# A change to a kernel

A Trainium2 kernel in raw Bass. Each change is traced through the code before it is run; then its result is given, and at the end why.

## The inputs

From the reference program:

~~~python
kernel_name = 'mk_sandwich_d1_jaxref_r8_8b87e7'
~~~

The reference program's inputs, by name, type and shape:

~~~text
L0_attn_hidden_states: float32 [2, 512, 512]
L0_attn_Wq_a: float32 [512, 192]
L0_attn_q_a_ln_w: float32 [192]
L0_attn_Wq_b: float32 [192, 6144]
L0_attn_Wkv_a: float32 [512, 128]
L0_attn_kv_a_ln_w: float32 [64]
L0_attn_Wkv_b: float32 [64, 8192]
L0_attn_Wo: float32 [4096, 512]
L0_ffn_w1q: float32 [1376, 128]
L0_ffn_a1: float32 [2, 512]
L0_ffn_b1: float32 [1376, 2]
L0_ffn_w3q: float32 [1376, 128]
L0_ffn_a3: float32 [2, 512]
L0_ffn_b3: float32 [1376, 2]
L0_ffn_w2q: float32 [512, 344]
L0_ffn_a2: float32 [2, 1376]
L0_ffn_b2: float32 [512, 2]
~~~

## The kernel

This version passes the check below. Parts that the changes do not touch are left out, as marked.

~~~python
import concourse.bass as bass
from concourse import mybir
import numpy as np
F32 = mybir.dt.float32
F32R = mybir.dt.float32r
ALU = mybir.AluOpType
ACT = mybir.ActivationFunctionType
AX = mybir.AxisListType
P = 128
BATCH, SEQ, D = 2, 512, 512
TOK = BATCH * SEQ
TB = TOK // P
QB = SEQ // P
DC = D // P
H, PAIRS = 32, 16
RQ, RKV = 192, 64
NOPE, ROPE, VD = 128, 64, 128
HR = ROPE // 2
LAT = RQ + RKV + ROPE
SCALE = float(NOPE + ROPE) ** -0.5
LN_EPS, RMS_EPS = 1e-5, 1e-6
BIG = 3.0e38
XB = 5
YB = (0, 1, 4)
TQ = (XB, 4)
UNITS = 2 * QB
PU = BATCH * UNITS
HID, RANK = 1376, 2
FOLD = 4
W2C = HID // FOLD
RT = (W2C + P - 1) // P
RROWS = [min(P, W2C - P * r) for r in range(RT)]
SQ_COLS = 2 * 2 * P + 2 * RKV + 2 * 2 * ROPE
SV_COLS = 2 * RKV + 2 * D
LORA_SCALE = 0.5
CST_BYTES = 4 * (3 * SEQ + 8)
# ... lines 37 to 39 left out
    def __init__(self, nc, start, end):
        self.nc, self.at, self.end = nc, start, end
    def take(self, name, shape, dt=F32):
        t = self.nc.alloc_sbuf_tensor_at(name, shape, dt, offset=self.at)
        self.at += (4 * int(np.prod(shape[1:])) + 31) // 32 * 32
        assert self.at <= self.end, (name, self.at, self.end)
        return t
def build(nc, x_d, wa_d, lnw_d, cst_d, kcs_d, sq_d, sv_d, w13_d, bs_d, a13_d, a2_d, w2_d, b2_d, out_d):
    wvo_d = nc.dram_tensor("wvo_scratch", [PAIRS, P, D], F32, kind="Internal").ap()
# ... lines 49 to 71 left out
    sv = att.take("sv", [P, SV_COLS])
    qt_hi = att.take("qt_hi", [P, BATCH, 2, SEQ], F32R)
    qt_lo = att.take("qt_lo", [P, BATCH, 2, SEQ], F32R)
    small = att.take("small", [P, 64])
    qrot = att.take("qrot", [P, 2, SEQ])
    qswp = att.take("qswp", [P, 2, SEQ])
    ss = att.take("ss", [P, 2, SEQ])
# ... lines 79 to 139 left out
    wd_lo = ff3.take("wd_lo", [P, RT, D], F32R)
    z2 = ff3.take("z2", [P, 2, D])
    yo = ff3.take("yo", [P, 2, D])
    st3 = ff3.take("st3", [P, 2, 16])
    bank = [nc.alloc_psum_tensor(f"bank{i}", [P, 512], F32) for i in range(8)]
    def slot(q):
        return (15, 14, 13, 12, 11, 10, 5, 4, 3, 2, 9, 8, 7, 6, 1, 0)[q]
    def product(t):
        return t % 2 if t else 6
    def sems(phase, words):
        return Semaphores((n, nc.alloc_semaphore(f"{phase}_{n}")) for n in words.split())
    f = sems("first", """eps_set table_set stats_made_raw ident_zero ident_made wa_in lnw_in cst_in kcs_in stats_made std_made rstd_made xn_made
        x_turned xt_hi_made xt_split wa_hi_made wa_split lat_made squares_summed std_rms_made rstd_rms_made
        qn_made krot_parts kvn_made qk_turned qk_hi_made qk_split""")
    x_in = [nc.alloc_semaphore(f"x_in{t}") for t in range(TB)]
    a = sems("attention", """s_seen rinv_seen sq_in sv_in wq_made wq_hi_made wq_split q_made q_rotated pe_added qt_hi_made qt_split
        s_made s_masked exp_made p_turned p_moved o_made rinv_made rb_made r_made r_moved o_scaled
        wvo_made wvo_moved wvo_out""")
    c = sems("projection", """rstd2_made xn2_made wv_in0 wv_in1 wv_in2 wv_copied wv_hi_made wv_split o_hi_made o_split o_used x1_in w13_in bs_in a13_in
        dve_step std1_made z_made std2_made fold_made dots_raw dots_made o_lo_made lt_zero y_turned xt2_moved lp_hi_made lp_split""")
    g = sems("forward", """wd_in b2_in a2_in w_hi_made w_split xf_hi_made xf_split bs_hi_made bs_split bs_fixed wd_hi_made wd_split
        gate_made up_made silu_made gu_made la_made fold_added fs_hi_made fs_split l2_hi_made l2_split
        b2_hi_made b2_lo_made b2_split y_made moments_raw moments_made std_made rstd_made shift_made z_made out_made
        out_sent0 out_sent1""")
    xb = x_d.rearrange("b (t p) d -> (b t) p d", p=P)
    ob = out_d.rearrange("b (t p) d -> (b t) p d", p=P)
    block = nc.Block()
    with block:
        @block.sync
        def _(sp):
            sp.dma_start(xa[:, 0, :], xb[0]).then_inc(x_in[0], 16)
            sp.dma_start(wa[:, :, :], wa_d).then_inc(f.wa_in, 16)
            for t in range(1, 4):
                sp.dma_start(xa[:, t, :], xb[t]).then_inc(x_in[t], 16)
            sp.dma_start(lnw[:, :], lnw_d).then_inc(f.lnw_in, 16)
            sp.dma_start(kcs[:, :, :, :], kcs_d).then_inc(f.kcs_in, 16)
            sp.dma_start(sq[:, :], sq_d[0]).then_inc(a.sq_in, 16)
            for t in range(4, TB):
                sp.dma_start(xa[:, t, :], xb[t]).then_inc(x_in[t], 16)
            sp.dma_start(cst[:, :], cst_d).then_inc(f.cst_in, 16)
            sp.dma_start(sv[:, :], sv_d[0]).then_inc(a.sv_in, 16)
            with nc.sync.Fori(0, PAIRS - 1) as p:
                sp.wait_ge(a.wq_split, p + 1)
                sp.dma_start(sq[:, :], sq_d[bass.ds(p + 1, 1)].rearrange("a p n -> p (a n)")).then_inc(a.sq_in, 16)
                sp.wait_ge(a.wvo_made, p + 1)
                sp.dma_start(sv[:, :], sv_d[bass.ds(p + 1, 1)].rearrange("a p n -> p (a n)")).then_inc(a.sv_in, 16)
                sp.wait_ge(a.wvo_moved, p + 1)
                sp.dma_start(wvo_d[bass.ds(p, 1)].rearrange("a p n -> p (a n)"), vs[:, :]).then_inc(a.wvo_out, 16)
            sp.wait_ge(a.q_made, 4 * PAIRS)
            for k in range(PAIRS // 2):
                if k == 4:
                    sp.wait_ge(a.wvo_moved, PAIRS)
                    sp.dma_start(wvo_d[PAIRS - 1], vs[:, :]).then_inc(a.wvo_out, 16)
                if k >= 3:
                    sp.wait_ge(c.wv_split, 2 * (k - 2))
                if k == PAIRS // 2 - 1:
                    sp.wait_ge(a.wvo_out, 16 * PAIRS)
                sp.dma_start(wv_raw[:, k % 3, :, :], wvo_d[2 * k:2 * k + 2].rearrange("a p n -> p a n"))\
                  .then_inc((c.wv_in0, c.wv_in1, c.wv_in2)[k % 3], 16)
            sp.wait_ge(a.o_scaled, 2 * PAIRS)
            sp.dma_start(x1[:, :, :], xb.rearrange("t p d -> p t d")).then_inc(c.x1_in, 16)
            sp.wait_ge(c.wv_split, PAIRS)
            sp.dma_start(a13[:, :, :], a13_d).then_inc(c.a13_in, 16)
            sp.dma_start(w13[:, :, :], w13_d).then_inc(c.w13_in, 16)
            sp.dma_start(bs[:, :], bs_d).then_inc(c.bs_in, 16)
            sp.wait_ge(c.o_used, 2 * TB)
            sp.dma_start(a2[:, :, :, :], a2_d).then_inc(g.a2_in, 16)
            sp.dma_start(b2[:, :], b2_d).then_inc(g.b2_in, 16)
            sp.wait_ge(c.dots_made, TB)
            sp.dma_start(wd[:, :, :], w2_d).then_inc(g.wd_in, 16)
            for t in range(TB):
                sp.wait_ge(g.out_made, t + 1)
                sp.dma_start(ob[t], yo[:, t % 2, :]).then_inc((g.out_sent0, g.out_sent1)[t % 2], 16)
            for sent in (g.out_sent0, g.out_sent1):
                sp.wait_ge(sent, 16 * (TB // 2))
        @block.gpsimd
        def _(pool):
            nc.gpsimd.memset(ident[:, :], 0.0).then_inc(f.ident_zero, 1)
            pool.wait_ge(f.ident_zero, 1)
            nc.gpsimd.affine_select(out=ident[:, :], in_=ident[:, :], compare_op=ALU.not_equal, fill=1.0,
                                    base=0, pattern=[[-1, P]], channel_multiplier=1).then_inc(f.ident_made, 1)
            for k in range(DC):
                pool.wait_ge(f.wa_hi_made, k + 1)
                nc.gpsimd.tensor_tensor(wa_lo[:, k, :], wa[:, k, :], wa_hi[:, k, :].bitcast(F32), ALU.subtract)\
                  .then_inc(f.wa_split, 1)
            def add_rotated(gi, h, spread_before=None):
                if spread_before is not None:
                    pool.wait_ge(a.rb_made, spread_before)
                pool.wait_ge(a.q_rotated, gi + 1)
                nc.gpsimd.tensor_tensor(qrot[RKV:P, h, :], qrot[RKV:P, h, :], qswp[RKV:P, h, :], ALU.add)\
                  .then_inc(a.pe_added, 1)
            def spread(m, added, first=False):
                pool.wait_ge(a.pe_added, added)
                pool.wait_ge(a.rinv_made, m + 1)
                if not first:
                    pool.wait_ge(a.r_made, m)
                pool.sem_inc(a.rinv_seen, 1)
                nc.gpsimd.tensor_copy(rb[:, :, :, :],
                                      rinv.rearrange("p (h i) -> p i h", h=2).unsqueeze(3).to_broadcast([P, QB, 2, RKV]))\
                  .then_inc(a.rb_made, 1)
            def body(p, first=False, last=False):
                for h in range(2):
                    add_rotated(4 * p + 2 + h, h, 2 * p if h == 0 and not first else None)
                spread(2 * p, 4 * p + 4, first)
                if not last:
                    for h in range(2):
                        add_rotated(4 * p + 4 + h, h, 2 * p + 1 if h == 0 else None)
                spread(2 * p + 1, 4 * p + (4 if last else 6))
            for h in range(2):
                add_rotated(h, h)
            body(0, first=True)
            with nc.gpsimd.Fori(1, PAIRS - 1) as p:
                body(p)
            body(PAIRS - 1, last=True)
            for t in range(1, TB):
                for hh in (1,) if t == 1 else (0, 1):
                    pool.wait_ge(c.o_hi_made, 2 * t + hh + 1)
                    nc.gpsimd.tensor_tensor(o_s[:, hh, 1, :, :], ot[:, t, 8 * hh:8 * hh + 8, :],
                                            o_s[:, hh, 0, :, :].bitcast(F32), ALU.subtract).then_inc(c.o_lo_made, 1)
            for hf in range(2):
                for r in range(RT):
                    n = RROWS[r]
                    for k in range(1, FOLD):
                        pool.wait_ge(g.gu_made, 12 * hf + 4 * r + k + 1)
                        if (hf, r, k) != (0, 0, 1):
                            pool.wait_ge(g.fold_added, 3 * (3 * hf + r) + k - 1)
                        at = lambda q: (12 * hf + 4 * r + q) % 8
                        nc.gpsimd.tensor_tensor(fs[0:n, hf, r, :], gu[0:n, at(0), :] if k == 1 else fs[0:n, hf, r, :],
                                                gu[0:n, at(k), :], ALU.add).then_inc(g.fold_added, 1)
        @block.scalar
        def _(act):
            def lat_view(t):
                return bank[2 + t % 2]
            def weights_hi(w, first=False):
                act.wait_ge(a.wq_made, w + 1)
                if not first:
                    act.wait_ge(a.q_made, 4 * w)
                pv = bank[XB][:, 0:4 * RKV].rearrange("p (k h n) -> p k h n", k=2, h=2)
                rv = sq[:, SQ_COLS - 4 * ROPE:SQ_COLS].rearrange("p (k h n) -> p k h n", k=2, h=2)
                nc.scalar.activation(w1_hi[:, :, 0:RKV], pv[:, 0], ACT.Copy)
                nc.scalar.activation(w1_hi[:, :, RKV:P], rv[:, 0], ACT.Copy)
                nc.scalar.activation(w2[:, :, 0:RKV], pv[:, 1], ACT.Copy)
                nc.scalar.activation(w2[:, :, RKV:P], rv[:, 1], ACT.Copy).then_inc(a.wq_hi_made, 1)
            def query_hi(gi, b, h, s_done=None):
                act.wait_ge(a.pe_added, gi + 1)
                if s_done is not None:
                    act.wait_ge(a.s_made, s_done)
                nc.scalar.activation(qt_hi[:, b, h, :], qrot[:, h, :], ACT.Copy).then_inc(a.qt_hi_made, 1)
            def exponent(U, k, s_first=False, old=None):
                n = P * (k % QB + 1)
                act.wait_ge(a.s_masked, U + 1)
                if not s_first:
                    act.wait_ge(a.p_turned, U - 3)
                if old is not None:
                    act.wait_ge(a.rinv_made, old)
                nc.scalar.activation(pr[:, k % 4, 0:n], ss[:, k % 2, 0:n], ACT.Exp, bias=negmax[:, k % 8:k % 8 + 1],
                                     scale=-1.0, accum_out=rsum[:, k:k + 1]).then_inc(a.exp_made, 1)
            def move_p(U, k, old=None):
                i, h, b = k % QB, k // QB % 2, k // UNITS
                act.wait_ge(a.p_turned, U + 1)
                if old is not None:
                    act.wait_ge(a.o_made, old)
                nc.scalar.activation(pt[:, b, h, 0:i + 1, i * P:(i + 1) * P],
                                     bank[2 + k % 2][:, 0:(i + 1) * P].rearrange("p (j q) -> p j q", q=P),
                                     ACT.Copy).then_inc(a.p_moved, 1)
            def move_r(m, first=False):
                act.wait_ge(a.r_made, m + 1)
                if not first:
                    act.wait_ge(a.o_scaled, m)
                nc.scalar.activation(rsb[:, :], bank[XB][:, :], ACT.Copy).then_inc(a.r_moved, 1)
            def split_weights(q):
                act.wait_ge((c.wv_in0, c.wv_in1, c.wv_in2)[q // 2 % 3], 16 * (q // 6 + 1))
                nc.scalar.activation(wv[:, slot(q), 0, :], wv_raw[:, q // 2 % 3, q % 2, :], ACT.Copy)\
                  .then_inc(c.wv_hi_made, 1)
            def split_output(t, hh):
                if t:
                    act.wait_ge(c.o_used, 2 * t + hh - 1)
                if hh:
                    act.wait_ge(a.o_scaled, 2 * PAIRS - (1 if t < QB else 0))
                nc.scalar.activation(o_s[:, hh, 0, :, :], ot[:, t, 8 * hh:8 * hh + 8, :], ACT.Copy)\
                  .then_inc(c.o_hi_made, 1)
            def lora_hi(u):
                act.wait_ge(c.y_turned, u + 1)
                nc.scalar.activation(lg[0:96, u * P:(u + 1) * P], bank[4][0:96, 0:P], ACT.Copy,
                                     scale=cst[0:96, 3 * SEQ:3 * SEQ + 1])
                nc.scalar.activation(lu[0:96, u * P:(u + 1) * P], bank[4][0:96, 0:P], ACT.Copy,
                                     scale=cst[0:96, 3 * SEQ + 1:3 * SEQ + 2]).then_inc(c.lp_hi_made, 1)
            def second_deviation(u):
                act.wait_ge(c.dve_step, 7 * u + 7)
                nc.scalar.activation(st2[:, 8:9], st2[:, 7:8], ACT.Sqrt, bias=eps_ln).then_inc(c.std2_made, 1)
            def move_turned(u):
                act.wait_ge(c.y_turned, u + 1)
                nc.scalar.activation(xft[:, u * P:(u + 1) * P], bank[4][:, P:2 * P], ACT.Copy).then_inc(c.xt2_moved, 1)
            def body(p, first=False, last=False):
                for k in range(PU):
                    if last and k == 6:
                        split_output(0, 0)
                    if last and k in (13, 14):
                        if k == 13:
                            act.wait_ge(a.o_made, 2 * PAIRS - 1)
                        split_weights(k - 7)
                    move_p(PU * p + k, k, 2 * p - 1 + k // UNITS if k % UNITS == 0 and not first else None)
                    n = k + 2
                    if n < PU:
                        exponent(PU * p + n, n, first and n < 4, 2 * p if n == UNITS and not first else None)
                    elif not last:
                        exponent(PU * p + n, n - PU, False, 2 * p + 1 if n == PU else None)
                    if k == (3 if first else 1) and not last:
                        weights_hi(p + 1)
                    if k in (2, 4):
                        h = (k - 2) // 2
                        query_hi(4 * p + 2 + h, 1, h, None if first else PU * (p - 1) + UNITS + QB * (h + 1))
                    if k in (10, 12) and not last:
                        h = (k - 10) // 2
                        query_hi(4 * p + 4 + h, 0, h, PU * p + QB * (h + 1))
                    if k == 5 and not first:
                        move_r(2 * p - 1)
                    if k == 12:
                        move_r(2 * p, first)
                    if k == 9:
                        act.wait_ge(a.wvo_made, p + 1)
                        if not first:
                            act.wait_ge(a.wvo_out, 16 * p)
                        nc.scalar.activation(vs[:, :], bank[XB][:, :], ACT.Copy).then_inc(a.wvo_moved, 1)
            act.wait_ge(f.eps_set, 1)
            nc.scalar.activation(eps[:, 2:3], eps_ln, ACT.Sqrt).then_inc(f.table_set, 1)
            def deviation(t):
                act.wait_ge(f.stats_made, t + 1)
                nc.scalar.activation(st1[:, t, 8:9], st1[:, t, 7:8], ACT.Sqrt, bias=eps_ln).then_inc(f.std_made, 1)
# ... lines 369 to 431 left out
                    if u:
                        act.wait_ge(c.dots_made, u)
                    nc.scalar.activation(xn2[:, :], bank[product(u)][:, :], ACT.Identity, scale=st2[:, 9:10],
                                         bias=st2[:, 10:11]).then_inc(c.z_made, 1)
                if t + 1 < TB:
                    split_output(t + 1, 0)
                if 0 <= t - 1 < TB - 1:
                    second_deviation(t - 1)
                if 2 <= t < TB:
                    move_turned(t - 2)
                    lora_hi(t - 2)
                if t == 4:
                    act.wait_ge(c.o_used, 6)
                    act.wait_ge(c.o_lo_made, 3)
                    act.wait_ge(c.w13_in, 16)
                if t in (4, 5):
                    nc.scalar.activation(w13_hi[:, t - 4, :], w13[:, t - 4, :], ACT.Copy).then_inc(g.w_hi_made, 1)
                if t == 6:
                    act.wait_ge(c.o_lo_made, 7)
                    act.wait_ge(c.bs_in, 16)
                    nc.scalar.activation(bs_s[:, :], bs[:, :], ACT.Copy).then_inc(g.bs_hi_made, 1)
                    act.wait_ge(c.xt2_moved, QB)
                    nc.scalar.activation(xf_hi[:, 0:SEQ], xft[:, 0:SEQ], ACT.Copy).then_inc(g.xf_hi_made, 1)
            def down_hi(hf, r):
                n = RROWS[r]
                act.wait_ge(g.fold_added, 3 * (3 * hf + r + 1))
                nc.scalar.activation(fs_hi[0:n, hf, r, :], fs[0:n, hf, r, :], ACT.Copy).then_inc(g.fs_hi_made, 1)
            def lora_down_hi(hf):
                act.wait_ge(g.la_made, RT * (hf + 1))
                nc.scalar.activation(l2[:, hf, :], bank[3][:, :], ACT.Copy, scale=LORA_SCALE).then_inc(g.l2_hi_made, 1)
            for hf in range(2):
                for n in range(12):
                    G, rows = 12 * hf + n, RROWS[n // FOLD]
                    act.wait_ge(g.gate_made, G + 1)
                    if G >= 2:
                        act.wait_ge(g.gu_made, G - 1)
                    nc.scalar.activation(sg[0:rows, G % 2, :], bank[5 + G % 2][0:rows, :], ACT.Silu)\
                      .then_inc(g.silu_made, 1)
                    if G == 1:
                        second_deviation(TB - 1)
                    if G == 3:
                        move_turned(TB - 2)
                        lora_hi(TB - 2)
                    if G == 9:
                        move_turned(TB - 1)
                        lora_hi(TB - 1)
                        act.wait_ge(c.xt2_moved, TB)
                        nc.scalar.activation(xf_hi[:, SEQ:TOK], xft[:, SEQ:TOK], ACT.Copy).then_inc(g.xf_hi_made, 1)
                    if G == 8:
                        act.wait_ge(g.wd_in, 16)
                        nc.scalar.activation(wd_hi[:, :, :], wd[:, :, :], ACT.Copy).then_inc(g.wd_hi_made, 1)
                    if n in (7, 11):
                        down_hi(hf, n // FOLD - 1)
                    if G == 13:
                        down_hi(0, RT - 1)
                    if G == 14:
                        lora_down_hi(0)
                    if G == 7:
                        act.wait_ge(g.b2_in, 16)
                        nc.scalar.activation(b2_s[:, :], b2[:, :], ACT.Copy).then_inc(g.b2_hi_made, 1)
            down_hi(1, RT - 1)
            lora_down_hi(1)
            for t in range(TB):
                act.wait_ge(g.moments_made, t + 1)
                nc.scalar.activation(st3[:, t % 2, 8:9], st3[:, t % 2, 7:8], ACT.Sqrt, bias=eps_ln)\
                  .then_inc(g.std_made, 1)
                act.wait_ge(g.shift_made, t + 1)
                nc.scalar.activation(z2[:, t % 2, :], bank[YB[t % 3]][:, :], ACT.Identity, scale=st3[:, t % 2, 9:10],
                                     bias=st3[:, t % 2, 10:11]).then_inc(g.z_made, 1)
        @block.vector
        def _(dve):
            def weights_lo(w):
                dve.wait_ge(a.wq_hi_made, w + 1)
                pv = bank[XB][:, 0:4 * RKV].rearrange("p (k h n) -> p k h n", k=2, h=2)
                rv = sq[:, SQ_COLS - 4 * ROPE:SQ_COLS].rearrange("p (k h n) -> p k h n", k=2, h=2)
                for cols, src in ((slice(0, RKV), pv), (slice(RKV, P), rv)):
                    nc.vector.tensor_tensor(w1_lo[:, :, cols], src[:, 0], w1_hi[:, :, cols].bitcast(F32), ALU.subtract)
                    last = nc.vector.tensor_tensor(w2[64:P, :, cols], src[64:P, 1], w2[64:P, :, cols].bitcast(F32),
                                                   ALU.subtract)
                last.then_inc(a.wq_split, 1)
            def rotate_swapped(gi, h, first=False):
                dve.wait_ge(a.q_made, gi + 1)
                if not first:
                    dve.wait_ge(a.pe_added, gi - 1)
                G = bank[6 + h]
                nc.vector.tensor_tensor(qswp[64:96, h, :], G[96:128, :], sin1[96:128, :], ALU.mult)
                nc.vector.tensor_tensor(qswp[96:128, h, :], G[64:96, :], sin1[64:96, :], ALU.mult)
            def rotate_own(gi, h, first=False):
                if not first:
                    dve.wait_ge(a.qt_split, gi - 1)
                nc.vector.tensor_tensor(qrot[:, h, :], bank[6 + h][:, :], cos1, ALU.mult).then_inc(a.q_rotated, 1)
            def query_lo(gi, b, h):
                dve.wait_ge(a.qt_hi_made, gi + 1)
                nc.vector.tensor_tensor(qt_lo[:, b, h, :], qrot[:, h, :], qt_hi[:, b, h, :].bitcast(F32), ALU.subtract)\
                  .then_inc(a.qt_split, 1)
            def mask_and_max(U, k, first=False):
                n = P * (k % QB + 1)
                dve.wait_ge(a.s_made, U + 1)
                if not first:
                    dve.wait_ge(a.exp_made, U - 1)
                dve.sem_inc(a.s_seen, 1)
                nc.vector.tensor_tensor_reduce(out=ss[:, k % 2, 0:n], in0=bank[k % 2][:, 0:n], in1=mask[:, SEQ - n:SEQ],
                                               scale=-SCALE, scalar=3.4e38, op0=ALU.add, op1=ALU.min,
                                               accum_out=negmax[:, k % 8:k % 8 + 1]).then_inc(a.s_masked, 1)
            def invert(m, b, first=False):
                dve.wait_ge(a.exp_made, UNITS * (m + 1))
                if not first:
                    dve.wait_ge(a.rb_made, m)
                nc.vector.reciprocal(rinv, rsum[:, UNITS * b:UNITS * (b + 1)]).then_inc(a.rinv_made, 1)
            def scale_o(m, p, b):
                dve.wait_ge(a.r_moved, m + 1)
                dve.wait_ge(a.o_made, m + 1)
                nc.vector.tensor_tensor(ot[:, b * QB:(b + 1) * QB, bass.ds(p, 1), :].rearrange("p t a n -> p t (a n)"),
                                        bank[4][:, :].rearrange("p (t n) -> p t n", t=QB),
                                        rsb[:, :].rearrange("p (t n) -> p t n", t=QB), ALU.mult).then_inc(a.o_scaled, 1)
            def split_weights(q):
                raw = wv_raw[:, q // 2 % 3, q % 2, :]
                if q < 6:
                    dve.wait_ge((c.wv_in0, c.wv_in1, c.wv_in2)[q // 2], 16)
                    nc.vector.tensor_copy(wv[:, slot(q), 0, :], raw).then_inc(c.wv_copied, 1)
                    dve.wait_ge(c.wv_copied, q + 1)
                else:
                    dve.wait_ge(c.wv_hi_made, q - 5)
                nc.vector.tensor_tensor(wv[:, slot(q), 1, :], raw, wv[:, slot(q), 0, :].bitcast(F32), ALU.subtract)\
                  .then_inc(c.wv_split, 1)
            def split_output(t, hh):
                dve.wait_ge(c.o_hi_made, 2 * t + hh + 1)
                nc.vector.tensor_tensor(o_s[:, hh, 1, :, :], ot[:, t, 8 * hh:8 * hh + 8, :],
                                        o_s[:, hh, 0, :, :].bitcast(F32), ALU.subtract).then_inc(c.o_split, 1)
            def lora_lo(u):
                dve.wait_ge(c.lp_hi_made, u + 1)
                for k, l in enumerate((lg, lu)):
                    last = nc.vector.scalar_tensor_tensor(l[64:96, u * P:(u + 1) * P], bank[4][64:96, 0:P],
                                                          cst[64:96, 3 * SEQ + k:3 * SEQ + k + 1],
                                                          l[64:96, u * P:(u + 1) * P].bitcast(F32),
                                                          ALU.mult, ALU.subtract)
                last.then_inc(c.lp_split, 1)
            def body(p, first=False, last=False):
                for k in range(PU):
                    n = k + 2
                    if n < PU or not last:
                        mask_and_max(PU * p + n, n % PU)
                    if last and k == 7:
                        split_output(0, 0)
                    if last and k >= 8:
                        split_weights(k - 8)
                    if k == (4 if first else 2) and not last:
                        weights_lo(p + 1)
                    b, r, gi = (1, k, 4 * p + 2) if k < UNITS else (0, k - UNITS, 4 * p + 4)
                    if k < UNITS or not last:
                        if first and k in (1, 2):
                            rotate_swapped(gi + k - 1, k - 1)
                            if k == 1:
                                rotate_own(gi, 0)
                        elif first and k == 3:
                            rotate_own(gi + 1, 1)
                        elif r == 1:
                            rotate_swapped(gi + 1, 1)
                        elif r in (0, 2) and not (first and k == 0):
                            rotate_own(gi + r // 2, r // 2)
                        if r in (3, 5):
                            query_lo(gi + r // 2 - 1, b, r // 2 - 1)
                        if r == 7 and not last:
                            rotate_swapped(gi + 2, 0)
                    if k == 6 and not first:
                        scale_o(2 * p - 1, p - 1, 1)
                    if k == 13:
                        scale_o(2 * p, p, 0)
                    if k == 7:
                        invert(2 * p, 0, first)
                    if k == 15:
                        invert(2 * p + 1, 1)
            nc.vector.memset(eps_ln, LN_EPS)
            nc.vector.memset(eps_rms, RMS_EPS).then_inc(f.eps_set, 1)
            def moments(t):
                dve.wait_ge(x_in[t], 16)
                nc.vector.bn_stats(st1[:, t, 0:6], xa[:, t, :]).then_inc(f.stats_made_raw, 1)
                dve.wait_ge(f.stats_made_raw, t + 1)
                nc.vector.bn_aggr(st1[:, t, 6:8], st1[:, t, 0:6]).then_inc(f.stats_made, 1)
            def normalise(t):
                dve.wait_ge(f.std_made, t + 1)
                nc.vector.reciprocal(st1[:, t, 9:10], st1[:, t, 8:9]).then_inc(f.rstd_made, 1)
                dve.wait_ge(f.rstd_made, t + 1)
                nc.vector.tensor_scalar(xn[:, t, :], xa[:, t, :], st1[:, t, 6:7], st1[:, t, 9:10],
                                        ALU.subtract, ALU.mult).then_inc(f.xn_made, 1)
            moments(0)
            for t in range(TB + 4):
                if 0 <= t - 2 < TB:
                    u = t - 2
                    dve.wait_ge(f.xt_hi_made, u + 1)
                    nc.vector.tensor_tensor(xt_lo[:, u % 4, :, :], bank[u % 2][:, :].rearrange("p (c n) -> p c n", c=DC),
                                            xt_hi[:, u % 4, :, :].bitcast(F32), ALU.subtract).then_inc(f.xt_split, 1)
                if 0 <= t - 3 < TB:
                    u = t - 3
                    lat, q = bank[2 + u % 2], u % QB
                    if u == 0:
                        dve.wait_ge(f.lnw_in, 16)
                        dve.wait_ge(f.kcs_in, 16)
                    dve.wait_ge(f.std_rms_made, u + 1)
                    nc.vector.reciprocal(st1[:, u, 14:16], st1[:, u, 12:14]).then_inc(f.rstd_rms_made, 1)
                    nc.vector.tensor_tensor(kra[:, u, :], lat[:, RQ + RKV:LAT], kcs[:, q, 0, :], ALU.mult)\
                      .then_inc(f.krot_parts, 1)
                    nc.vector.tensor_tensor(krb[:, u, 0:HR], lat[:, LAT - HR:LAT], kcs[:, q, 1, 0:HR], ALU.mult)\
                      .then_inc(f.krot_parts, 1)
                    nc.vector.tensor_tensor(krb[:, u, HR:ROPE], lat[:, RQ + RKV:LAT - HR], kcs[:, q, 1, HR:ROPE],
                                            ALU.mult).then_inc(f.krot_parts, 1)
                    dve.wait_ge(f.rstd_rms_made, u + 1)
                    rq, rc = st1[:, u, 14:15], st1[:, u, 15:16]
                    nc.vector.scalar_tensor_tensor(qn[:, u, 0:RQ], lat[:, 0:RQ], rq, lnw[:, 0:RQ], ALU.mult, ALU.mult)
                    nc.vector.scalar_tensor_tensor(qn[:, u, RQ:2 * P], lat[:, P:RQ], rq, lnw[:, P:RQ], ALU.mult, ALU.mult)\
                      .then_inc(f.qn_made, 1)
                    nc.vector.scalar_tensor_tensor(kvn[:, u, 0:RKV], lat[:, RQ:RQ + RKV], rc, lnw[:, RQ:RQ + RKV],
                                                   ALU.mult, ALU.mult)
                    dve.wait_ge(f.krot_parts, 3 * (u + 1))
                    nc.vector.tensor_tensor(kvn[:, u, RKV:P], kra[:, u, :], krb[:, u, :], ALU.add).then_inc(f.kvn_made, 1)
                if t < TB:
                    normalise(t)
                if t + 1 < TB:
                    moments(t + 1)
                if t == 2:
                    weights_lo(0)
                if 0 <= t - 4 < TB:
                    u = t - 4
                    tq = bank[TQ[u % 2]]
                    dve.wait_ge(f.qk_hi_made, u + 1)
                    nc.vector.tensor_tensor(ql_lo[:, :, u * P:(u + 1) * P],
                                            tq[:, 0:2 * P].rearrange("p (c n) -> p c n", c=2),
                                            ql_hi[:, :, u * P:(u + 1) * P].bitcast(F32), ALU.subtract)
                    nc.vector.tensor_tensor(kt_lo[:, u * P:(u + 1) * P], tq[:, 2 * P:3 * P],
                                            kt_hi[:, u * P:(u + 1) * P].bitcast(F32), ALU.subtract)\
                      .then_inc(f.qk_split, 1)
                if t == TB:
                    dve.wait_ge(f.cst_in, 16)
                if t in (TB, TB + 1):
                    rotate_swapped(t - TB, t - TB, first=True)
                    rotate_own(t - TB, t - TB, first=True)
                if t in (TB + 1, TB + 3):
                    h = (t - TB - 1) // 2
                    query_lo(h, 0, h)
                if t in (TB + 2, TB + 3):
                    mask_and_max(t - TB - 2, t - TB - 2, first=True)
            body(0, first=True)
            with nc.vector.Fori(1, PAIRS - 1) as p:
                body(p)
            body(PAIRS - 1, last=True)
            split_weights(8)
            split_weights(9)
            split_output(0, 1)
            scale_o(2 * PAIRS - 1, PAIRS - 1, 1)
            steps = [0]
            def step(ins, sem):
                steps[0] += 1
                ins.then_inc(sem, 1)
                dve.wait_ge(sem, steps[0])
            def statistics(st, src, sem):
                step(nc.vector.bn_stats(st[:, 0:6], src), sem)
                step(nc.vector.bn_aggr(st[:, 6:8], st[:, 0:6]), sem)
            def normalise_sum(u):
                dve.wait_ge(c.std2_made, u + 1)
                nc.vector.reciprocal(st2[:, 11:12], st2[:, 8:9]).then_inc(c.rstd2_made, 1)
                dve.wait_ge(c.rstd2_made, u + 1)
                nc.vector.tensor_scalar(xn2[:, :], x1[:, u, :], st2[:, 6:7], st2[:, 11:12],
                                        ALU.subtract, ALU.mult).then_inc(c.xn2_made, 1)
                dve.wait_ge(c.xn2_made, u + 1)
                if u:
                    dve.wait_ge(c.y_turned, u)
                nc.vector.tensor_reduce(fold[:, :], xn2[:, :].rearrange("p (c n) -> p n c", c=DC), AX.X, ALU.add)\
                  .then_inc(c.fold_made, 1)
            def lora_dots(u, js):
                if u == 0:
                    dve.wait_ge(c.a13_in, 16)
                    dve.wait_ge(c.lt_zero, 1)
                for j in js:
                    if u or j >= 2:
                        dve.wait_ge(c.dots_raw, 2 * RANK * u + j - 1)
                    nc.vector.tensor_tensor_reduce(out=dot[:, j % 2, :], in0=xn2[:, :], in1=a13[:, j, :], scale=1.0, scalar=0.0,
                                                   op0=ALU.mult, op1=ALU.add, accum_out=lt[:, j:j + 1])\
                      .then_inc(c.dots_raw, 1)
                if 2 * RANK - 1 in js:
                    dve.wait_ge(c.dots_raw, 2 * RANK * (u + 1))
                    nc.vector.tensor_copy(lt[:, 32:96].rearrange("p (g n) -> p g n", n=32)[:, :, 0:2 * RANK],
                                          lt[:, 0:2 * RANK].unsqueeze(1).to_broadcast([P, 2, 2 * RANK]))\
                      .then_inc(c.dots_made, 1)
            for q in range(10, PAIRS):
                split_weights(q)
            split_output(1, 0)
            nc.vector.memset(lt[:, :], 0.0).then_inc(c.lt_zero, 1)
            for t in range(TB + 1):
                if 0 <= t - 1 < TB:
                    dve.wait_ge(c.o_used, 2 * t)
                    statistics(st2, bank[product(t - 1)][:, :], c.dve_step)
                if 0 <= t - 1 < TB:
                    u = t - 1
                    dve.wait_ge(c.std1_made, u + 1)
                    step(nc.vector.reciprocal(st2[:, 9:10], st2[:, 8:9]), c.dve_step)
                    step(nc.vector.tensor_scalar(st2[:, 10:11], st2[:, 6:7], st2[:, 9:10], -1.0, ALU.mult, ALU.mult),
                         c.dve_step)
                    dve.wait_ge(c.z_made, u + 1)
                    if u == 0:
                        dve.wait_ge(c.x1_in, 16)
                    step(nc.vector.tensor_tensor(x1[:, u, :], x1[:, u, :], xn2[:, :], ALU.add), c.dve_step)
                    statistics(st2, x1[:, u, :], c.dve_step)
                    if t < TB:
                        normalise_sum(u)
                        lora_dots(u, range(2 * RANK))
                if 2 <= t < TB:
                    lora_lo(t - 2)
                if t in (4, 5):
                    dve.wait_ge(g.w_hi_made, t - 3)
                    nc.vector.tensor_tensor(w13_lo[:, t - 4, :], w13[:, t - 4, :], w13_hi[:, t - 4, :].bitcast(F32),
                                            ALU.subtract).then_inc(g.w_split, 1)
                if t == 6:
                    dve.wait_ge(g.bs_hi_made, 1)
                    nc.vector.tensor_tensor(bs_s[32:64, :], bs[32:64, :], bs_s[32:64, :].bitcast(F32), ALU.subtract)\
                      .then_inc(g.bs_split, 1)
                    dve.wait_ge(g.xf_hi_made, 1)
                    nc.vector.tensor_tensor(xf_lo[:, 0:SEQ], xft[:, 0:SEQ], xf_hi[:, 0:SEQ].bitcast(F32), ALU.subtract)\
                      .then_inc(g.xf_split, 1)
            def down_lo(hf, r):
                n = RROWS[r]
                dve.wait_ge(g.fs_hi_made, 3 * hf + r + 1)
                nc.vector.tensor_tensor(fs_lo[0:n, hf, r, :], fs[0:n, hf, r, :], fs_hi[0:n, hf, r, :].bitcast(F32),
                                        ALU.subtract).then_inc(g.fs_split, 1)
            def lora_down_lo(hf):
                dve.wait_ge(g.l2_hi_made, hf + 1)
                nc.vector.scalar_tensor_tensor(l2[:, hf, :], bank[3][:, :], cst[:, 3 * SEQ + 2:3 * SEQ + 3],
                                               l2[:, hf, :].bitcast(F32), ALU.mult, ALU.subtract).then_inc(g.l2_split, 1)
            for hf in range(2):
                for n in range(12):
                    G, rows = 12 * hf + n, RROWS[n // FOLD]
# ... lines 762 to 774 left out
                    if G == 9:
                        lora_lo(TB - 1)
                        dve.wait_ge(g.xf_hi_made, 2)
                        nc.vector.tensor_tensor(xf_lo[:, SEQ:TOK], xft[:, SEQ:TOK], xf_hi[:, SEQ:TOK].bitcast(F32),
                                                ALU.subtract).then_inc(g.xf_split, 1)
                    if G == 11:
                        dve.wait_ge(g.wd_hi_made, 1)
                        nc.vector.tensor_tensor(wd_lo[:, :, :], wd[:, :, :], wd_hi[:, :, :].bitcast(F32), ALU.subtract)\
                          .then_inc(g.wd_split, 1)
                    if G == 8:
                        dve.wait_ge(g.b2_hi_made, 1)
                        nc.vector.scalar_tensor_tensor(b2[:, :], b2[:, :], cst[:, 3 * SEQ + 3:3 * SEQ + 4],
                                                       b2_s[:, :].bitcast(F32), ALU.mult, ALU.subtract)\
                          .then_inc(g.b2_lo_made, 1)
                        dve.wait_ge(g.b2_lo_made, 1)
# ... lines 790 to 822 left out
        def _(pe):
            def three(out, w_hi, w_lo, x_hi, x_lo, start, stop):
                nc.tensor.matmul(out, w_hi, x_hi, start=start, stop=False)
                nc.tensor.matmul(out, w_hi, x_lo, start=False, stop=False)
                return nc.tensor.matmul(out, w_lo, x_hi, start=False, stop=stop)
            def absorb_query(w):
                pe.wait_ge(a.sq_in, 16 * (w + 1))
                for k in range(2):
                    for h in range(2):
                        last = nc.tensor.matmul(bank[XB][:, (2 * k + h) * RKV:(2 * k + h + 1) * RKV],
                                                sq[:, (2 * h + k) * P:(2 * h + k + 1) * P],
                                                sq[:, 4 * P + h * RKV:4 * P + (h + 1) * RKV], start=True, stop=True)
                last.then_inc(a.wq_made, 1)
            def query(gi, b, h, w=None, first=False):
                if w is not None:
                    pe.wait_ge(a.wq_split, w + 1)
                if not first:
                    pe.wait_ge(a.q_rotated, gi - 1)
                out, tok = bank[6 + h][:, :], slice(b * SEQ, (b + 1) * SEQ)
                three(out, w1_hi[:, h, :], w1_lo[:, h, :], ql_hi[:, 0, tok], ql_lo[:, 0, tok], True, False)
                nc.tensor.matmul(out, w2[:, h, :], ql_hi[:, 1, tok], start=False, stop=False)
                nc.tensor.matmul(out, w2[:, h, :], ql_lo[:, 1, tok], start=False, stop=True).then_inc(a.q_made, 1)
            def scores(U, k, gi, first=False):
                i, h, b = k % QB, k // QB % 2, k // UNITS
                if i == 0:
                    pe.wait_ge(a.qt_split, gi + 1)
                if not first:
                    pe.wait_ge(a.s_masked, U - 1)
                keys = slice(b * SEQ, b * SEQ + (i + 1) * P)
                three(bank[k % 2][:, 0:(i + 1) * P], qt_hi[:, b, h, i * P:(i + 1) * P], qt_lo[:, b, h, i * P:(i + 1) * P],
                      kt_hi[:, keys], kt_lo[:, keys], True, True).then_inc(a.s_made, 1)
            def turn_p(U, k, first=False):
                pe.wait_ge(a.exp_made, U + 1)
                if not first:
                    pe.wait_ge(a.p_moved, U - 1)
                for j in range(k % QB + 1):
                    last = nc.tensor.transpose(bank[2 + k % 2][:, j * P:(j + 1) * P], pr[:, k % 4, j * P:(j + 1) * P],
                                               ident[:, :])
                last.then_inc(a.p_turned, 1)
            def output(m, b, js, first=False):
                if 0 in js:
                    pe.wait_ge(a.p_moved, UNITS * (m + 1))
                    if not first:
                        pe.wait_ge(a.o_scaled, m)
                for j in js:
                    for h in range(2):
                        last = nc.tensor.matmul(bank[4][RKV * h:RKV * (h + 1), j * P:SEQ], kvn[:, QB * b + j, 0:RKV],
                                                pt[:, b, h, j, j * P:SEQ], start=(j == 0), stop=(j == QB - 1),
                                                skip_group_check=True)
                if QB - 1 in js:
                    last.then_inc(a.o_made, 1)
            def turn_r(m):
                pe.wait_ge(a.rb_made, m + 1)
                for i in range(QB):
                    last = nc.tensor.transpose(bank[XB][:, i * P:(i + 1) * P], rb[:, i, :, :].rearrange("p h n -> p (h n)"),
                                               ident[:, :])
                last.then_inc(a.r_made, 1)
            def absorb_output(p):
                pe.wait_ge(a.sv_in, 16 * (p + 1))
                for h in range(2):
                    last = nc.tensor.matmul(bank[XB][RKV * h:RKV * (h + 1), :], sv[:, h * RKV:(h + 1) * RKV],
                                            sv[:, 2 * RKV + h * D:2 * RKV + (h + 1) * D], start=True, stop=True)
                last.then_inc(a.wvo_made, 1)
# ... lines 886 to 900 left out
            def body(p, first=False, last=False):
                for k in range(PU):
                    n = k + 2
                    if n < PU:
                        scores(PU * p + n, n, 4 * p + n // QB)
                    elif not last:
                        scores(PU * p + n, n - PU, 4 * p + 4)
                    if k == (2 if first else 0) and not last:
                        if first:
                            pe.wait_ge(f.qk_split, TB - 1)
                        else:
                            pe.wait_ge(a.r_moved, 2 * p - 1)
                        absorb_query(p + 1)
                    if k == 1 and not first:
                        output(2 * p - 1, 1, [0])
                    if k == 2 and not first:
                        output(2 * p - 1, 1, [1])
                    if k == 3 and not first:
                        output(2 * p - 1, 1, [2, 3])
                    if k == 4 and not first:
                        if last:
                            pe.wait_ge(a.r_moved, 2 * p - 1)
                        else:
                            pe.wait_ge(a.wq_split, p + 2)
                        turn_r(2 * p - 1)
                    if k == 8:
                        if first:
                            pe.wait_ge(a.wq_split, p + 2)
                        else:
                            pe.wait_ge(a.r_moved, 2 * p)
                        absorb_output(p)
                    if k in (5, 7) and not last:
                        query(4 * p + 4 + k // 7, 0, k // 7, p + 1)
                    if k == 9:
                        output(2 * p, 0, [0], first)
                    if k == 10:
                        output(2 * p, 0, [1, 2, 3])
                    if last and k in (11, 12, 13, 14, 15):
                        project(0, 0, {11: (0,), 12: (1,), 13: (2,), 14: (3, 4), 15: (5,)}[k])
                    if k == 11:
                        pe.wait_ge(a.wvo_moved, p + 1)
                        turn_r(2 * p)
                    if k in (13, 15) and not last:
                        query(4 * p + 6 + k // 15, 1, k // 15)
                    turn_p(PU * p + k, k, first and k < 2)
                    if first and k < 2:
                        if k == 0:
                            pe.wait_ge(f.qk_split, TB)
                        query(2 + k, 1, k)
# ... lines 950 to 996 left out
            def turn_y(u):
                pe.wait_ge(c.fold_made, u + 1)
                pe.wait_ge(c.dots_made, u + 1)
                if u:
                    pe.wait_ge(c.xt2_moved, u)
                    pe.wait_ge(c.lp_split, u)
                nc.tensor.transpose(bank[4][:, P:2 * P], fold[:, :], ident[:, :])
                nc.tensor.transpose(bank[4][0:96, 0:P], lt[:, :], ident[:, :]).then_inc(c.y_turned, 1)
# ... lines 1005 to 1014 left out
            def gate_or_up(which, G, n, hf):
                r, k = n // FOLD, n % FOLD
                rows, j, tok = RROWS[r], k * W2C + r * P, slice(hf * SEQ, (hf + 1) * SEQ)
                out = bank[5 + G % 2 if which == 0 else (7, 2)[G % 2]][0:rows, :]
                three(out, w13_hi[:, which, j:j + rows], w13_lo[:, which, j:j + rows], xf_hi[:, tok], xf_lo[:, tok],
                      True, False)
                return nc.tensor.matmul(out, bs_s[:, j:j + rows], (lg, lu)[which][0:96, tok], start=False, stop=True)
            def lora_down(hf, r):
                G, rows = 12 * hf + 4 * r, RROWS[r]
                pe.wait_ge(g.a2_in, 16)
                pe.wait_ge(g.gu_made, G + 4)
                if hf and r == 0:
                    pe.wait_ge(g.l2_split, 1)
                for k in range(FOLD):
                    last = nc.tensor.matmul(bank[3][32 * k:32 * k + 32, :], a2[0:rows, r, k, :], gu[0:rows, (G + k) % 8, :],
                                            start=(r == 0), stop=(r == RT - 1), tile_position=(0, 32 * k),
                                            skip_group_check=True)
                last.then_inc(g.la_made, 1)
# ... lines 1033 to 1035 left out
            for hf in range(2):
                for n in range(12):
                    G = 12 * hf + n
# ... lines 1039 to 1073 left out
def kernel(**inputs):
    import concourse.bacc as bacc
    from concourse.bass_utils import run_bass_kernel_spmd
    I = {k.removeprefix("L0_"): np.asarray(v) for k, v in inputs.items()}
# ... lines 1078 to 1080 left out
    def put(shape, *parts):
        a = np.zeros(shape, f32)
        for at, v in parts:
            a[at] = v
        return a
# ... lines 1086 to 1130 left out
    args = [nc.dram_tensor(k, v.shape, F32, kind="ExternalInput").ap() for k, v in arrays.items()]
    out = nc.dram_tensor("out", x.shape, F32, kind="ExternalOutput").ap()
# ... lines 1133 to 1136 left out
~~~

## The check

Each version is built for the chip and then run in the instruction-level simulator with its race detector on. The run must end, and the outputs must be finite and agree with the reference within bounds. A version can fail by a data race, a semaphore race, a deadlock, NaN or inf, wrong values, a read of memory that it has not written, or a refusal by the build. The simulator fills memory that was never written with NaN and refuses most reads of bytes that still belong to an earlier tile. The race detector takes semaphore waits and drains, with what follows from them, as order. Queue order serves between TensorE's matmuls and transposes, except in the row-tile case below; on another engine it does not order a compute instruction's write after an earlier compute instruction's read, whatever the distance. It also counts as data races, when nothing orders them, two engines on one PSUM bank and 32-partition quadrant, reads included; two matmuls from different row tiles of one tiling mode into one bank and quadrant; and two Pool instructions in which different Q7 cores both read or both write the same 16 partitions, the cores being counted from each operand's start partition. A wait on an engine's compute instruction covers its earlier compute instructions. Most reads of SBUF or PSUM bytes last written under another tensor's name are refused, padding included.

## Change 1, to the kernel above

~~~diff
--- before.py
+++ after.py
@@ -228,6 +228,11 @@
                 pool.wait_ge(a.q_rotated, gi + 1)
                 nc.gpsimd.tensor_tensor(qrot[RKV:P, h, :], qrot[RKV:P, h, :], qswp[RKV:P, h, :], ALU.add)\
                   .then_inc(a.pe_added, 1)
+            def query_lo(gi, b, h, added):
+                pool.wait_ge(a.pe_added, added)
+                pool.wait_ge(a.qt_hi_made, gi + 1)
+                nc.gpsimd.tensor_tensor(qt_lo[:, b, h, :], qrot[:, h, :], qt_hi[:, b, h, :].bitcast(F32), ALU.subtract)\
+                  .then_inc(a.qt_split, 1)
             def spread(m, added, first=False):
                 pool.wait_ge(a.pe_added, added)
                 pool.wait_ge(a.rinv_made, m + 1)
@@ -240,13 +245,21 @@
             def body(p, first=False, last=False):
                 for h in range(2):
                     add_rotated(4 * p + 2 + h, h, 2 * p if h == 0 and not first else None)
+                for h in range(2):
+                    query_lo(4 * p + 2 + h, 1, h, 4 * p + 4)
                 spread(2 * p, 4 * p + 4, first)
                 if not last:
                     for h in range(2):
                         add_rotated(4 * p + 4 + h, h, 2 * p + 1 if h == 0 else None)
+                    for h in range(2):
+                        query_lo(4 * p + 4 + h, 0, h, 4 * p + 6)
                 spread(2 * p + 1, 4 * p + (4 if last else 6))
-            for h in range(2):
-                add_rotated(h, h)
+            add_rotated(0, 0)
+            query_lo(0, 0, 0, 1)
+            pool.wait_ge(a.qt_split, 1)
+            add_rotated(1, 1)
+            query_lo(1, 0, 1, 2)
+            pool.wait_ge(a.qt_split, 2)
             body(0, first=True)
             with nc.gpsimd.Fori(1, PAIRS - 1) as p:
                 body(p)
@@ -520,10 +533,6 @@
                 if not first:
                     dve.wait_ge(a.qt_split, gi - 1)
                 nc.vector.tensor_tensor(qrot[:, h, :], bank[6 + h][:, :], cos1, ALU.mult).then_inc(a.q_rotated, 1)
-            def query_lo(gi, b, h):
-                dve.wait_ge(a.qt_hi_made, gi + 1)
-                nc.vector.tensor_tensor(qt_lo[:, b, h, :], qrot[:, h, :], qt_hi[:, b, h, :].bitcast(F32), ALU.subtract)\
-                  .then_inc(a.qt_split, 1)
             def mask_and_max(U, k, first=False):
                 n = P * (k % QB + 1)
                 dve.wait_ge(a.s_made, U + 1)
@@ -589,8 +598,6 @@
                             rotate_swapped(gi + 1, 1)
                         elif r in (0, 2) and not (first and k == 0):
                             rotate_own(gi + r // 2, r // 2)
-                        if r in (3, 5):
-                            query_lo(gi + r // 2 - 1, b, r // 2 - 1)
                         if r == 7 and not last:
                             rotate_swapped(gi + 2, 0)
                     if k == 6 and not first:
@@ -665,9 +672,6 @@
                 if t in (TB, TB + 1):
                     rotate_swapped(t - TB, t - TB, first=True)
                     rotate_own(t - TB, t - TB, first=True)
-                if t in (TB + 1, TB + 3):
-                    h = (t - TB - 1) // 2
-                    query_lo(h, 0, h)
                 if t in (TB + 2, TB + 3):
                     mask_and_max(t - TB - 2, t - TB - 2, first=True)
             body(0, first=True)
~~~

### Trace

1. Hunks in order.
 - Pool gains `query_lo(gi, b, h, added)`: reads `qrot`, `qt_hi`; writes `qt_lo`; waits `pe_added`, `qt_hi_made`; increments `qt_split`.
 - Pool `body` gets two pairs of calls, b=1 before `spread(2p)` and b=0 before `spread(2p+1)`. The opening becomes add 0, lo 0, wait `qt_split` 1, add 1, lo 1, wait 2.
 - Vector's `query_lo` definition goes, with its `qt_hi_made` wait.
 - Its calls at r = 3 and 5 of the vector body go.
 - Its calls at t = TB+1 and TB+3 go.

2. Operand legality. `qt_lo` and `qt_hi` are SBUF F32R, `qrot` is SBUF F32, and no PSUM is touched, so the rule that GpSimd has no PSUM access holds. The form matches `wa_lo[:, k, :], wa[:, k, :], wa_hi[:, k, :].bitcast(F32), ALU.subtract`. Shapes are all [128, 512]. No space is added.

3. Counts of `qt_split`. Pool order gives lo 0, lo 1 (total 2); body 0 gives lo 2, 3, 4, 5; body p gives 4p+2..4p+5; the last body (p=15) gives lo 62, 63. Total 64, in gi order. Vector adds none now, so every wait on `qt_split` has one incrementing engine. That settles the semaphore-race question.

4. Are the values `query_lo` reads ready? For gi=4p+2, rows 0..63 of `qrot` come from vector's `rotate_own`, and `add_rotated` waited `q_rotated` gi+1. Rows 64..127 come from Pool's own add; the wait `pe_added` 4p+4 covers adds 4p+2 and 4p+3. `qt_hi_made` gi+1 covers ACT's copy. The second pair waits 4p+6 after adds 4p+4, 4p+5. At p=1 these are 8 and 10. The opening waits 1 and 2. All match.

5. Does Pool's write of `qt_lo` meet PE still reading the old contents? `query_hi` for b=1 waits `s_made` PU*(p-1)+8+4(h+1), and for b=0 PU*p+4(h+1); for p=1, h=0, b=1 that is 12, the end of body 0's units 8..11. Pool waits `qt_hi_made`, which follows that wait. It closes transitively.

6. Overwrite of `qrot`. Vector `rotate_own(gi)` waits `dve.wait_ge(a.qt_split, gi - 1)`, i.e. lo gi-2 on the same h. Lo gi-2 had waited on ACT's copy gi-2, so both readers are finished. For gi=2 the wait is 1, satisfied by lo 0. `add_rotated(gi)` follows `q_rotated` gi+1, so it inherits this. `qswp` is guarded by `pe_added` gi-1, unchanged.

7. Q7 cores. The Trainium skill's GPSIMD engine reference says consecutive Pool instructions are no barrier between the Q7 cores. Counted from start partition, `add_rotated` starts at 64, so cores 0..3 handle 64..127; `query_lo` starts at 0, so cores 4..7 handle those rows. Every neighbour pair needs a completion wait, even on unrelated tensors.
 - add then lo: the `pe_added` waits of step 4 close it.
 - lo 0 then add 1: `pool.wait_ge(a.qt_split, 1)`.
 - lo 1 then add 2 of body 0, which has `spread_before` None: `pool.wait_ge(a.qt_split, 2)`.
 - lo 4p+3 then `spread(2p)`: both start at 0, same cores.
 - `spread(2p)` then add 4p+4: waits `rb_made` 2p+1. This completion covers the earlier lo instructions too.
 - lo 4p+5, `spread(2p+1)`, then add 4(p+1)+2: waits `rb_made` 2(p+1), which is that spread. At p=0 the value is 2, made by spread 1.
 - The last body ends in two spreads with no add between; the later `o_s` and `fs` work starts at 0.
 No unordered pair remains.

8. Cycle question, first body. Add 3 needs `q_rotated` 4: vector k=3, which waits `qt_split` 2, already made. Lo 2 needs ACT k=2 and `pe_added` 4. Spread 0 then needs `rinv_made` 1, at vector k=7; nothing vector does before k=7 waits on spread 0. PE `scores` for unit 8 at k=6 waits `qt_split` 3, obtainable after ACT k=2. No cycle.

9. Middle trip p=1. Pool waits `rb_made` 2, then add 6 and add 7: vector k=0 and 2 with `qt_split` 5 and 6, from lo 4 and 5 of body 0. Those were issued ahead of spread 1, needing ACT k=10, 12 of body 0 only. Lo 6, 7 need ACT k=2, 4. Spread 2 needs `r_made` 2, from PE k=4, and `rinv_made` 3, from vector k=7. Add 8 and 9 follow `q_rotated` 9, 10 at k=8, 10. Lo 8 needs ACT k=10. PE at k=14 wants `qt_split` 9. ACT k=12 runs `query_hi` before `move_r`, and `turn_r` at PE k=11 needs only spread 2, already behind. No cycle. The last trip drops the b=0 part on all four engines alike.

10. Opening for deadlock. Add 1 now waits on lo 0, hence on `query_hi(0)`. ACT's placement of that call is left out, but `query_hi(0)` needs only `pe_added` 1, and `rotate_own(1, 1, first=True)` waits for nothing of Pool. No cycle appears in printed lines.

11. Lost transitive cover: `qt_split` used to cover vector's earlier work. `scores` for units 0..3 needs `kt_lo` tiles 0..3, written by t=7, before `rotate_own(0)` at t=8, which `q_rotated` 1 covers. Unit 0 overwrites bank 0, last read by vector for u=6 at t=8, before that same rotate. Unit 1 overwrites bank 1, read for u=7 at t=9; the PE opening is left out, but tile 7's latent product must read `xt_lo` after `xt_split` 8. Banks 2 and 3 are rewritten by `turn_p` after `exp_made` 1, thus after mask 0 at t=10, which follows the u=7 latents. Batch 1 waits `pe.wait_ge(f.qk_split, TB)`.

12. Memory sharing in the last body. Could `wv` slots 15 and 14, written by vector at k=8 and 9, lie over `qrot` while lo 63 still runs? Vector meets a chain from `qt_split` 64 only at k=10, through `s_made` of unit 12. The offsets are left out. The slots the printed waits pair with attention memory are 5..2, written after b=0's `o_made` 31, which fits the 16 KiB b=0 half of `pt`. The DMA into `wv_raw` is released by `q_made` 64 and `x1` by `o_scaled` 32; the latter follows spread 31, which covers lo 63. No printed line puts slot 15 or 14 on `qrot` or `qt_lo`. This stays a residual risk.

13. Weighing. Counts, readiness, overwrites and cycles all close. The riskiest new access is the crossing of Q7 cores between `query_lo` and the next `add_rotated`; it is closed by `pool.wait_ge(a.rb_made, spread_before)` in the loop and by the two opening `qt_split` waits. What remains rests on unseen offsets and the opening PE lines. The expectation is that the version passes.

Verdict before the run: it passes the check (chance of passing: 83 in 100).

### Result

The version passed the check. It also gave the right result on a Trainium2 chip.

## Why change 1 passed

A near version failed with a data race:

~~~text
RaceCondition: Serialization hazard (Pool instruction with Q7 core 0 reading SBUF partitions 64-79 then Pool instruction with Q7 core 4 reading SBUF partitions 64-79): the earlier instruction is Pool instruction #17 and engine Pool is only synchronized with Pool instructions through #16 when the current instruction issues; two Q7 cores both reading, or both writing, the same 16 SBUF partitions at the same time can corrupt data and hang the Pool engine (seen on trn2 hardware). Make the Pool engine wait for the earlier instruction's completion before it issues the current one.
Earlier instruction:
[cut]
~~~

From that version to this one:

~~~diff
--- before.py
+++ after.py
@@ -229,5 +229,6 @@
                 nc.gpsimd.tensor_tensor(qrot[RKV:P, h, :], qrot[RKV:P, h, :], qswp[RKV:P, h, :], ALU.add)\
                   .then_inc(a.pe_added, 1)
-            def query_lo(gi, b, h):
+            def query_lo(gi, b, h, added):
+                pool.wait_ge(a.pe_added, added)
                 pool.wait_ge(a.qt_hi_made, gi + 1)
                 nc.gpsimd.tensor_tensor(qt_lo[:, b, h, :], qrot[:, h, :], qt_hi[:, b, h, :].bitcast(F32), ALU.subtract)\
@@ -246,5 +247,5 @@
                     add_rotated(4 * p + 2 + h, h, 2 * p if h == 0 and not first else None)
                 for h in range(2):
-                    query_lo(4 * p + 2 + h, 1, h)
+                    query_lo(4 * p + 2 + h, 1, h, 4 * p + 4)
                 spread(2 * p, 4 * p + 4, first)
                 if not last:
@@ -252,11 +253,11 @@
                         add_rotated(4 * p + 4 + h, h, 2 * p + 1 if h == 0 else None)
                     for h in range(2):
-                        query_lo(4 * p + 4 + h, 0, h)
+                        query_lo(4 * p + 4 + h, 0, h, 4 * p + 6)
                 spread(2 * p + 1, 4 * p + (4 if last else 6))
             add_rotated(0, 0)
-            query_lo(0, 0, 0)
+            query_lo(0, 0, 0, 1)
             pool.wait_ge(a.qt_split, 1)
             add_rotated(1, 1)
-            query_lo(1, 0, 1)
+            query_lo(1, 0, 1, 2)
             pool.wait_ge(a.qt_split, 2)
             body(0, first=True)
~~~

The easiest break is the step from a Pool instruction starting at partition 64 to one starting at 0. `add_rotated` works on `qrot[RKV:P, h, :]`, so core 0 takes partitions 64-79. `query_lo` reads `qrot[:, h, :]` from partition 0, so core 4 takes them. The rule is in the message and the check: two Pool instructions in which different Q7 cores read the same 16 partitions need a completion wait or an explicit drain between them. That the two halves h are different bytes does not help.

In `body`, both adds are issued before both subtractions. In the near version `query_lo(4 * p + 2, ...)` waited only for `qt_hi_made` 4p+3. `query_hi` waits `pe_added` gi+1, so this proved add 4p+2 complete but not add 4p+3. That fits "synchronized ... through #16" with #17 outstanding; likely these are adds 2 and 3 of `body(0)`, though the cut message does not name them.

The passing version's `pool.wait_ge(a.pe_added, added)` with 4p+4, and 4p+6 for the b=0 pair, covers the second add. In the opening, `qt_hi_made` already covered the single add. From `query_lo` back to an add, `pool.wait_ge(a.qt_split, 1)` and `2` guard the opening, and `pool.wait_ge(a.rb_made, spread_before)` guards the loop.

The trace in hindsight. The forecast was right. Step 7 decided it, with step 4's counts: 4p+4 and 4p+6 cover both adds, 8 and 10 at p=1. Step 7 has one false sentence: "Every neighbour pair needs a completion wait". Where two neighbours share no bytes, only pairs in which different cores both read or both write the same 16 partitions need a wait or an explicit drain; two adds both start at 64, and `query_lo` and `spread` both start at 0. The step's own conclusions survive. Step 9 says that `turn_r` at PE k=11 "needs only spread 2"; the line before it also waits `pe.wait_ge(a.wvo_moved, p + 1)`, which ACT signals at its k=9, ahead of its k=12, so the conclusion of no cycle stands. Steps 10, 11 and 12 rested partly on left-out lines: ACT's opening, PE's opening, and the buffer offsets. The pass settles those doubts for the simulator's check, and the chip run separately gave the right result.

To carry over. When work moves to Pool beside instructions with another start partition, check that each switch waits for the latest earlier Pool instruction on those partitions: a wait chained through another engine may prove only an older one complete.
